# A change to a kernel

A Trainium2 kernel in raw Bass. Each change is traced through the code before it is run; then its result is given, and at the end why.

## The reference

~~~python
import numpy as np
import jax
import jax.numpy as jnp
def _softmax(x, axis=-1):
    return jax.nn.softmax(x, axis=axis)
def _gelu(x):
    return jax.nn.gelu(x, approximate=True)
def _silu(x):
    return jax.nn.silu(x)
def _sigmoid(x):
    return jax.nn.sigmoid(x)
def _layernorm(x, axis=-1, eps=1e-05):
    m = jnp.mean(x, axis=axis, keepdims=True)
    v = jnp.var(x, axis=axis, keepdims=True)
    return (x - m) / jnp.sqrt(v + eps)
def _scatter_add(tgt, idx, src, axis=0):
    return tgt.at[idx].add(src)
def _segment_sum(src, seg, n):
    return jax.ops.segment_sum(src, seg, n)
kernel_name = 'mk_adj_preln_d1_adj_r2_d9f50c'
def setup_inputs(seed: int=0):
    np.random.seed(seed)
    _w = jnp.asarray
    def _rec_inputs():
        import jax
        import jax.numpy as jnp
        _gk = jax.random.key(seed)
        x = -0.000929 + 1 * jax.random.normal(jax.random.fold_in(_gk, 1), (8192, 64), jnp.float32)
        _a = jax.random.bernoulli(jax.random.fold_in(_gk, 2), 0.000488281, (8192, 8192))
        _a = jnp.logical_or(_a, jnp.swapaxes(_a, -1, -2))
        _a = jnp.logical_or(_a, jnp.eye(8192, dtype=bool))
        _af = _a.astype(jnp.float32)
        adj = _af
        return (x, adj)
    x, adj = _rec_inputs()
    def _L0_gnn_setup():
        import jax, jax.numpy as jnp
        import numpy as np
        N = 8192
        D_IN = 64
        D_OUT = 64
        EDGE_P = 0.002
        key = jax.random.key(seed)
        kx, ka, kw = jax.random.split(key, 3)
        X = jax.random.normal(kx, (N, D_IN), dtype=jnp.float32)
        adj = (jax.random.uniform(ka, (N, N)) < EDGE_P).astype(jnp.float32)
        W = jax.random.normal(kw, (D_OUT, 2 * D_IN), dtype=jnp.float32) * (1.0 / np.sqrt(2 * D_IN))
        return {'X': X, 'adj': adj, 'W': W}
    _L0_gnn_all = _L0_gnn_setup()
    _L0_gnn_in = {k: v for k, v in _L0_gnn_all.items() if k in ('W',)}
    del _L0_gnn_all
    return {'x': x, 'adj': adj, 'L0_gnn_W': _L0_gnn_in['W']}
def reference(x, adj, L0_gnn_W):
    import jax
    import jax.numpy as jnp
    def _L0_gnn_ref(X, adj, W):
        import jax, jax.numpy as jnp
        import numpy as np
        N = 8192
        D_IN = 64
        D_OUT = 64
        EDGE_P = 0.002
        deg = jnp.sum(adj, axis=1, keepdims=True)
        nb_agg = adj @ X / jnp.maximum(deg, 1.0)
        X_cat = jnp.concatenate([X, nb_agg], axis=1)
        out = X_cat @ W.T
        return jax.nn.relu(out)
    h = jnp.maximum(_layernorm(x, axis=-1), 0.0)
    x = x + _L0_gnn_ref(h, adj, L0_gnn_W)
    return x
_drawn_inputs = setup_inputs
def setup_inputs(seed=0):
    import zlib
    import numpy as np
    out = dict(_drawn_inputs(seed))
    spreads = {}
    factors = {}
    for name, (base, spread) in spreads.items():
        noise = np.random.default_rng([zlib.crc32(name.encode()), seed]).standard_normal(out[name].shape)
        drawn = base * np.exp(spread * noise) if base else spread * noise
        out[name] = jnp.asarray(drawn.astype(out[name].dtype))
    for name, factor in factors.items():
        out[name] = (out[name] * factor).astype(out[name].dtype)
    return out
~~~

## The kernel

This version passes the check below. Lines that stand in the diff are not repeated here, as marked.

~~~python
import concourse.bass as bass
from concourse import mybir
from contextlib import ExitStack
def gnn_layer(nc: bass.Bass, x: bass.AP, adj: bass.AP, adj_parts: bass.AP, w: bass.AP, out: bass.AP):
    F32 = mybir.dt.float32
    ALU = mybir.AluOpType
    ACT = mybir.ActivationFunctionType
    AX = mybir.AxisListType
    P = 128
    D = w.shape[1]
    NT = x.shape[1] // D
    RING = adj.shape[1]
    PIECE = adj.shape[3]
    NG, _, C = out.shape
    PARTS = adj_parts.shape[0]
    PC = C // PARTS
    S = 4
    SLOTS = RING // S
    CHUNK = S * PIECE
    NP = adj.shape[0] * RING // (NG - 1)
    NCH = NP // S
    TP = NT // NP
# ... lines 23 to 28 stand in the diff
    BPC = CW // C
    MPB = C // P
# ... lines 31 to 42 stand in the diff
            return ctx.enter_context(nc.sbuf_tensor(name, shape, F32))
        def bank(name):
            return ctx.enter_context(nc.psum_tensor(name, [P, C], F32))
        def sem(name):
            return ctx.enter_context(nc.semaphore(name))
        ring = sb("ring", [P, RING * PIECE])
# ... lines 49 to 59 stand in the diff
        w2 = sb("w2", [P, P])
        neg_mean = sb("neg_mean", [P, NT])
        var = sb("var", [P, NT])
        std = sb("std", [P, NT])
        rstd = sb("rstd", [P, NT])
# ... lines 65 to 88 stand in the diff
        var_ready = sem("var_ready")
        std_ready = sem("std_ready")
        h_ready = sem("h_ready")
        x_transposed = sem("x_transposed")
# ... lines 93 to 108 stand in the diff
        def piece(j):
            return ring[:, j * PIECE:(j + 1) * PIECE]
        def slot(k):
            return ring[:, k % SLOTS * CHUNK:(k % SLOTS + 1) * CHUNK]
        def of_slot(k):
# ... lines 114 to 134 stand in the diff
                sp.dma_start(slot(k), src).then_inc(slot_landed[k % SLOTS], 16)
# ... lines 136 to 145 stand in the diff
                    sp.wait_ge(pieces_used, WHOLE + (m + 1) * S)
                    sp.wait_ge(pieces_added, WHOLE + (m + 1) * S)
                sp.dma_start(ring[:, at:at + width],
                             last_chunks[1, m][:, at % CHUNK:at % CHUNK + width]).then_inc(tail_landed[i], 16)
        @block.gpsimd
        def _(pool):
            nc.gpsimd.memset(w1[:, :], 0.0).then_inc(acc_read, 1)
# ... lines 153 to 161 stand in the diff
            act.wait_ge(w_zeroed, 1)
            for half in range(2):
                q = slice(half * D, (half + 1) * D)
                act.dma_start(w1[q, q], w[0:D, :]).then_inc(w_landed, 16)
                act.dma_start(w2[q, q], w[D:2 * D, :]).then_inc(w_landed, 16)
            def square(c):
                act.wait_ge(centred, c + 1)
                if c >= 2:
                    act.wait_ge(var_ready, c - 1)
                nc.scalar.activation(sq[:, c % 2 * CW:(c % 2 + 1) * CW], xh[:, c * CW:(c + 1) * CW],
                                     ACT.Square).then_inc(squared, 1)
            def root_of_var(c):
                act.wait_ge(var_ready, c + 1)
                nc.scalar.activation(std[:, c * CT:(c + 1) * CT], var[:, c * CT:(c + 1) * CT],
                                     ACT.Sqrt).then_inc(std_ready, 1)
            def copy_out(c, filled, banks, dst, done):
                for b in range(BPC):
                    act.wait_ge(filled, c * BPC + b + 1)
                    at = c * CW + b * C
# ... lines 181 to 186 stand in the diff
                copy_out(c, projected, p_mm, proj, proj_ready)
            x_out(0)
            square(0)
            x_out(1)
            square(1)
            root_of_var(0)
# ... lines 193 to 228 stand in the diff
        def _(dve):
            chain = [0]
            def step(ins):
                chain[0] += 1
                ins.then_inc(ln_chain, 1)
                dve.wait_ge(ln_chain, chain[0])
            def view(t, c):
                return t[:, c * CW:(c + 1) * CW].rearrange("p (t f) -> p t f", f=D)
            def over_features(t, c):
                return t[:, c * CT:(c + 1) * CT].unsqueeze(2).to_broadcast([P, CT, D])
            def centre(c):
                dve.wait_ge(x_landed[c], 16)
                m = neg_mean[:, c * CT:(c + 1) * CT]
                step(nc.vector.tensor_reduce(m, view(xh, c), AX.X, ALU.add))
                step(nc.vector.tensor_scalar(m, m, -1.0 / D, None, ALU.mult))
                dve.wait_ge(x_transposed, (c + 1) * BPC)
                nc.vector.tensor_tensor(view(xh, c), view(xh, c), over_features(neg_mean, c),
                                        ALU.add).then_inc(centred, 1)
            def variance(c):
                dve.wait_ge(squared, c + 1)
                v = var[:, c * CT:(c + 1) * CT]
                s = sq[:, c % 2 * CW:(c % 2 + 1) * CW].rearrange("p (t f) -> p t f", f=D)
                step(nc.vector.tensor_reduce(v, s, AX.X, ALU.add))
                nc.vector.tensor_scalar(v, v, 1.0 / D, EPS, ALU.mult, ALU.add).then_inc(var_ready, 1)
            def normalise(c):
                dve.wait_ge(std_ready, c + 1)
                q = slice(c * CT, (c + 1) * CT)
                step(nc.vector.reciprocal(rstd[:, q], std[:, q]))
                step(nc.vector.tensor_tensor(corr[:, q], var[:, q], rstd[:, q], ALU.mult))
                step(nc.vector.tensor_tensor(corr[:, q], corr[:, q], rstd[:, q], ALU.mult))
                step(nc.vector.tensor_scalar(corr[:, q], corr[:, q], -0.5, 1.5, ALU.mult, ALU.add))
                step(nc.vector.tensor_tensor(rstd[:, q], rstd[:, q], corr[:, q], ALU.mult))
                nc.vector.scalar_tensor_tensor(view(xh, c), view(xh, c), 0.0, over_features(rstd, c),
                                               ALU.max, ALU.mult).then_inc(h_ready, 1)
            centre(0)
            centre(1)
            variance(0)
            centre(2)
            normalise(0)
            variance(1)
            centre(3)
            normalise(1)
            variance(2)
            normalise(2)
            variance(3)
            normalise(3)
            def accumulate(to, so_far, js, before, past=0):
                for i, j in enumerate(js):
                    fresh = so_far is not acc and so_far is not lead
                    if not fresh:
                        dve.wait_ge(pieces_added, before)
# ... lines 280 to 310 stand in the diff
                dve.wait_ge(finish_chain, n * STEPS + 4)
                nc.vector.scalar_tensor_tensor(here, tmp, 0.0, here, ALU.max, ALU.add).then_inc(finished, 1)
            open_group(0, 0)
# ... lines 314 to 372 stand in the diff
            def transposes(c, src, banks, done):
                for b in range(BPC):
                    for i in range(MPB):
# ... lines 376 to 405 stand in the diff
                    pe.wait_ge(x_t_ready, (c - 1) * BPC)
                transposes(c, xh, x_banks[c % 2], x_transposed)
            for c in range(CH):
                pe.wait_ge(h_ready, c + 1)
# ... lines 410 to 498 stand in the diff
    from concourse import mybir
    from concourse.bass_utils import run_bass_kernel_spmd
    n, d = x.shape
    rows, halves, pairs, ring, pieces, parts = 128, 2, 4, 16, 32, 2
    tiles = n // rows
    groups = tiles // (halves * pairs)
    a = np.asarray(adj).reshape(rows, groups, pairs, halves, rows, tiles)
    whole = a[:, :-1].reshape(rows, groups - 1, pairs, halves, rows, pieces, tiles // pieces)
    last = a[:, -1].reshape(rows, parts, pairs // parts, halves, rows, ring, tiles // ring)
    arrays = {
        "x": np.ascontiguousarray(np.asarray(x).reshape(rows, tiles * d)),
        "adj": np.ascontiguousarray(whole.transpose(1, 5, 4, 6, 3, 2, 0)).reshape(
            (groups - 1) * pieces // ring, ring, rows, -1),
        "adj_parts": np.ascontiguousarray(last.transpose(1, 5, 4, 6, 3, 2, 0)).reshape(parts, ring, rows, -1),
        "w": np.ascontiguousarray(np.asarray(L0_gnn_W).T),
    }
    nc = bacc.Bacc("TRN2", target_bir_lowering=False, num_devices=1)
    aps = {k: nc.dram_tensor(k, v.shape, mybir.dt.from_np(v.dtype), kind="ExternalInput").ap()
           for k, v in arrays.items()}
    out = nc.dram_tensor("out", (groups, halves * d, pairs * rows), mybir.dt.float32, kind="ExternalOutput").ap()
    gnn_layer(nc, aps["x"], aps["adj"], aps["adj_parts"], aps["w"], out)
    r = run_bass_kernel_spmd(nc, [arrays], core_ids=[0])
    y = r.results[0]["out"].reshape(groups, halves, d, pairs, rows)
    return np.ascontiguousarray(y.transpose(4, 0, 3, 1, 2)).reshape(n, d)
~~~

## The check

Each version is built for the chip and then run in the instruction-level simulator with its race detector on. The run must end, and the outputs must be finite and agree with the reference within bounds. A version can fail by a data race, a semaphore race, a deadlock, NaN or inf, wrong values, a read of memory that it has not written, or a refusal by the build. The simulator fills memory that was never written with NaN and refuses most reads of bytes that still belong to an earlier tile.

## Change 1, to the kernel above

~~~diff
--- before.py
+++ after.py
@@ -23,6 +23,7 @@
     TL = NT // RING
     LEAD = 2
     DIRECT = 4
+    PART_DIRECT = 2
     CH = 4
     CT = NT // CH
     CW = CT * D
@@ -31,12 +32,15 @@
     EPS = 1e-5
     STEPS = 4
     LAST = NG - 1
+    Q4 = P // S
     def by_group(a):
-        a = a.rearrange("(g r) (j s) p c -> g (r j) (s p c)", r=NP // RING, s=S)
-        return a.rearrange("g j (q e) -> g j q e", q=P)
+        a = a.rearrange("(g r) (j a v) p c -> g (r j) v a (p c)", r=NP // RING, a=S, v=TL // TP)
+        return a.rearrange("g j v a (b e) -> g j v a b e", b=Q4)
     chunks = by_group(adj)
     chunks_ahead = by_group(adj[NP // RING:])
-    last_chunks = adj_parts.rearrange("r (j s) p c -> r j (s p c)", s=S).rearrange("r j (q e) -> r j q e", q=P)
+    last_chunks = adj_parts.rearrange("r (j a) p c -> r j (a p c)", a=S).rearrange("r j (q e) -> r j q e", q=P)
+    def chunk(of, g, k):
+        return of[g, k // 2, k % 2]
     ctx = ExitStack()
     with ctx:
         def sb(name, shape):
@@ -49,11 +53,14 @@
         acc = sb("acc", [P, PIECE])
         lead = sb("lead", [P, PIECE])
         proj = sb("proj", [P, NT * D])
-        proj_more = sb("proj_more", [P, NT * D // 2])
         h_t = sb("h_t", [P, NT * D])
         x_t = sb("x_t", [P, NT * D])
         agg_sb = sb("agg_sb", [P, C])
         tmp_sb = sb("tmp_sb", [P, C])
+        quarters_sb = sb("quarters_sb", [P, C])
+        pick = sb("pick", [P, P + D])
+        pair = sb("pair", [P, D])
+        hp_more = sb("hp_more", [P, C])
         ident = sb("ident", [P, P])
         ones = sb("ones", [P, D])
         w1 = sb("w1", [P, P])
@@ -65,24 +72,25 @@
         corr = sb("corr", [P, NT])
         xh = proj
         sq = acc
-        HALF = NT * D // 2
-        def proj_last(tile):
-            at = tile * D
-            return x_t[:, at:at + D] if at < HALF else proj_more[:, at - HALF:at - HALF + D]
         agg = bank("agg")
         deg = bank("deg")
         x_tr = [bank(f"x_tr{i}") for i in range(BPC)]
         h_tr = [bank(f"h_tr{i}") for i in range(BPC)]
         p_mm = [bank(f"p_mm{i}") for i in range(BPC)]
         x_banks = [x_tr, [agg, deg]]
-        p2_banks = [h_tr, p_mm]
         root = x_tr[0]
+        quarters = x_tr[1]
+        Q = P // 4
+        joined = h_tr[0]
+        hp = [[agg_sb, tmp_sb], [quarters_sb, hp_more]]
         x_landed = [sem(f"x_landed{c}") for c in range(CH)]
         w_landed = sem("w_landed")
         slot_landed = [sem(f"slot_landed{s}") for s in range(SLOTS)]
         w_zeroed = sem("w_zeroed")
         ident_zeroed = sem("ident_zeroed")
         consts_ready = sem("consts_ready")
+        pick_zeroed = sem("pick_zeroed")
+        pair_made = sem("pair_made")
         ln_chain = sem("ln_chain")
         centred = sem("centred")
         squared = sem("squared")
@@ -93,16 +101,18 @@
         h_transposed = sem("h_transposed")
         projected = sem("projected")
         x_t_ready = sem("x_t_ready")
+        hp_ready = sem("hp_ready")
         h_t_ready = sem("h_t_ready")
         proj_ready = sem("proj_ready")
-        projected_last = sem("projected_last")
-        proj_last_ready = sem("proj_last_ready")
         pieces_used = sem("pieces_used")
         pieces_added = sem("pieces_added")
         acc_read = sem("acc_read")
         finished = sem("finished")
+        quarters_read = sem("quarters_read")
+        deg_ready = sem("deg_ready")
         root_ready = sem("root_ready")
         agg_read = sem("agg_read")
+        joined_ready = sem("joined_ready")
         finish_chain = sem("finish_chain")
         out_stored = sem("out_stored")
         block = ctx.enter_context(nc.Block())
@@ -114,21 +124,22 @@
             return range(k % SLOTS * S, k % SLOTS * S + S)
         def landed(g, k):
             return g * (16 * NCH // SLOTS) + 16 * (k // SLOTS + 1)
-        TAIL = ([(2 * i * PIECE, 2 * PIECE) for i in range(4)] + [(i * PIECE, PIECE) for i in range(8, RING - 1)]
-                + [((RING - 1) * PIECE, PIECE // 2), ((RING - 1) * PIECE + PIECE // 2, PIECE // 4),
-                   ((RING - 1) * PIECE + 3 * PIECE // 4, PIECE // 4)])
+        HALF, QUARTER = PIECE // 2, PIECE // 4
+        TAIL = ([(2 * i * PIECE, 2 * PIECE) for i in range(4)] + [(i * PIECE, PIECE) for i in range(8, RING - 2)]
+                + [((RING - 2) * PIECE + i * HALF, HALF) for i in range(3)]
+                + [((RING - 1) * PIECE + i * QUARTER, QUARTER) for i in range(2, 4)])
         tail_landed = [sem(f"tail_landed{i}") for i in range(len(TAIL))]
-        PART_DIRECT = (11, 12)
-        TAIL_DIRECT = (7, 8)
-        CLOSED = RING - 4
+        TAIL_DIRECT = (6, 7)
+        CLOSED = 8
         WHOLE = LAST * NP
-        FOLDED = WHOLE + RING + CLOSED + 7
+        FOLDS = 2 * (RING - CLOSED) - 2
+        FOLDED = WHOLE + RING + CLOSED + FOLDS + 1
         @block.sync
         def _(sp):
             for c in range(CH):
                 sp.dma_start(xh[:, c * CW:(c + 1) * CW], x[:, c * CW:(c + 1) * CW]).then_inc(x_landed[c], 16)
             for k in range(SLOTS):
-                sp.dma_start(slot(k), chunks[0, k]).then_inc(slot_landed[k], 16)
+                sp.dma_start(slot(k), chunk(chunks, 0, k)).then_inc(slot_landed[k], 16)
             def reload(g, k, src):
                 sp.wait_ge(pieces_used, g * NP + (k + 1) * S)
                 sp.wait_ge(pieces_added, g * NP + (k + 1) * S)
@@ -136,10 +147,10 @@
             with sp.Fori(0, LAST - 1) as g:
                 for k in range(NCH):
                     ahead = k + SLOTS
-                    reload(g, k, chunks[g, ahead] if ahead < NCH else chunks_ahead[g, ahead - NCH])
+                    reload(g, k, chunk(chunks, g, ahead) if ahead < NCH else chunk(chunks_ahead, g, ahead - NCH))
             for k in range(NCH):
                 ahead = k + SLOTS
-                reload(LAST - 1, k, chunks[LAST - 1, ahead] if ahead < NCH else last_chunks[0, ahead - NCH])
+                reload(LAST - 1, k, chunk(chunks, LAST - 1, ahead) if ahead < NCH else last_chunks[0, ahead - NCH])
             for i, (at, width) in enumerate(TAIL):
                 m = at // CHUNK
                 if at % CHUNK == 0:
@@ -153,9 +164,23 @@
             nc.gpsimd.memset(w2[:, :], 0.0).then_inc(w_zeroed, 1)
             nc.gpsimd.memset(ones[:, :], 1.0).then_inc(finished, 1)
             nc.gpsimd.memset(ident[:, :], 0.0).then_inc(ident_zeroed, 1)
+            nc.gpsimd.memset(pick[:, :], 0.0).then_inc(pick_zeroed, 1)
+            nc.gpsimd.memset(pair[:, :], 0.0).then_inc(pair_made, 1)
             pool.wait_ge(ident_zeroed, 1)
             nc.gpsimd.affine_select(out=ident[:, :], in_=ident[:, :], compare_op=ALU.not_equal, fill=1.0, base=0,
                                     pattern=[[-1, P]], channel_multiplier=1).then_inc(consts_ready, 1)
+            pool.wait_ge(pick_zeroed, 1)
+            for i in range(4):
+                pool.wait_ge(consts_ready, 2 * i + 1)
+                nc.gpsimd.memset(pick[i * Q:i * Q + 1, i // 2 * D:(i // 2 + 1) * D], 1.0).then_inc(consts_ready, 1)
+                pool.wait_ge(consts_ready, 2 * i + 2)
+                nc.gpsimd.memset(pick[i * Q:i * Q + 1, P:P + D], 1.0).then_inc(consts_ready, 1)
+            for i in range(2):
+                pool.wait_ge(pair_made, i + 1)
+                if i == 0:
+                    pool.wait_ge(consts_ready, 9)
+                nc.gpsimd.affine_select(out=pair[:, :], in_=pair[:, :], compare_op=ALU.not_equal, fill=1.0,
+                                        base=-i * D, pattern=[[-1, D]], channel_multiplier=1).then_inc(pair_made, 1)
         @block.scalar
         def _(act):
             act.wait_ge(acc_read, 1)
@@ -181,6 +206,15 @@
                     nc.scalar.copy(dst[:, at:at + C], banks[b][:, :]).then_inc(done, 1)
             def x_out(c):
                 copy_out(c, x_transposed, x_banks[c % 2], x_t, x_t_ready)
+            def hp_out(c):
+                if c >= 2:
+                    act.wait_ge(projected, (c - 1) * BPC)
+                for b in range(BPC):
+                    act.wait_ge(h_transposed, c * BPC + b + 1)
+                    for v in range(2):
+                        src = h_tr[b][:, :].rearrange("f (a v b s) -> f v a b s", a=2, v=2, s=S)[:, v]
+                        dst = hp[c % 2][v][:, :].rearrange("f (s a b) -> f a b s", s=S, a=S)[:, 2 * b:2 * b + 2]
+                        nc.scalar.copy(dst, src).then_inc(hp_ready, 1)
             def h_out(c):
                 copy_out(c, h_transposed, h_tr, h_t, h_t_ready)
             def p_out(c):
@@ -193,36 +227,44 @@
             square(2)
             x_out(2)
             root_of_var(1)
+            hp_out(0)
             h_out(0)
             p_out(0)
             x_out(3)
             square(3)
             root_of_var(2)
+            hp_out(1)
             h_out(1)
             p_out(1)
             root_of_var(3)
+            hp_out(2)
             h_out(2)
             p_out(2)
+            hp_out(3)
             h_out(3)
             p_out(3)
-            def copy_aggregate(used, n, width):
+            def copy_aggregate(used):
                 act.wait_ge(pieces_used, used)
-                nc.scalar.copy(agg_sb[:, 0:width], agg[:, 0:width]).then_inc(agg_read, 1)
-                act.wait_ge(finished, n + 2)
+                nc.scalar.copy(agg_sb[:, :], agg[:, :]).then_inc(agg_read, 1)
+            def copy_quarters(n):
+                act.wait_ge(acc_read, n + 2)
+                nc.scalar.copy(quarters_sb[:, :], quarters[:, :]).then_inc(quarters_read, 1)
             with act.Fori(0, LAST - 1) as g:
-                copy_aggregate(g * NP + NP, g, C)
+                copy_aggregate(g * NP + NP)
+                copy_quarters(g)
+                act.wait_ge(finished, g + 2)
                 act.dma_start(out[g], x_t[:, bass.ts(g, C)]).then_inc(out_stored, 16)
-            act.wait_ge(out_stored, 16 * (LAST - 1))
-            for f in range(CH * BPC):
-                act.wait_ge(projected_last, f + 1)
-                at = f * C
-                dst = x_t[:, at:at + C] if at < HALF else proj_more[:, at - HALF:at - HALF + C]
-                nc.scalar.copy(dst, p2_banks[f // 2 % 2][f % 2][:, :]).then_inc(proj_last_ready, 1)
-            copy_aggregate(WHOLE, LAST - 1, C)
+            copy_aggregate(WHOLE)
+            copy_quarters(LAST - 1)
+            act.wait_ge(finished, LAST + 1)
             act.dma_start(out[LAST - 1], x_t[:, (LAST - 1) * C:LAST * C]).then_inc(out_stored, 16)
-            copy_aggregate(WHOLE + RING, LAST, PC)
+            copy_aggregate(WHOLE + RING)
+            copy_quarters(LAST)
+            act.wait_ge(finished, LAST + 2)
             act.dma_start(out[LAST][:, 0:PC], x_t[:, LAST * C:LAST * C + PC]).then_inc(out_stored, 16)
-            copy_aggregate(WHOLE + 2 * RING, LAST + 1, PC)
+            copy_quarters(LAST + 1)
+            copy_aggregate(WHOLE + 2 * RING)
+            act.wait_ge(finished, LAST + 3)
             act.dma_start(out[LAST][:, PC:C], x_t[:, LAST * C + PC:NG * C]).then_inc(out_stored, 16)
             act.wait_ge(out_stored, 16 * (LAST + PARTS))
         @block.vector
@@ -280,31 +322,32 @@
                     grown = 1 + fresh + (past if i == len(js) - 1 else 0)
                     nc.vector.tensor_tensor(to[:, :], so_far[:, :], piece(j), ALU.add).then_inc(pieces_added, grown)
                     before, so_far = before + grown, to
-            def open_group(g, before):
-                for k in range(LEAD):
+            def open_group(g, before, chunks_led=LEAD):
+                for k in range(chunks_led):
                     dve.wait_ge(slot_landed[k % SLOTS], landed(g, k))
                     if k == 0:
                         accumulate(lead, piece(0), of_slot(0)[1:], before)
                     else:
                         accumulate(lead, lead, of_slot(k), before + k * S)
-            def rest_of_group(g, before):
-                for k in range(LEAD, NCH):
-                    if k == DIRECT:
+            def rest_of_group(g, before, first=LEAD, end=NCH, direct=DIRECT):
+                for k in range(first, end):
+                    if k == direct:
                         continue
                     dve.wait_ge(slot_landed[k % SLOTS], landed(g, k))
-                    if k == LEAD:
+                    if k == first:
                         dve.wait_ge(acc_read, g + 1)
-                    accumulate(acc, lead if k == LEAD else acc, of_slot(k), before + k * S,
-                               past=S if k == DIRECT - 1 else 0)
-            def finish(n, width, columns):
+                    accumulate(acc, lead if k == first else acc, of_slot(k), before + k * S,
+                               past=S if k + 1 == direct else 0)
+            def finish(n, columns, aggregated, ready):
+                width = columns.stop - columns.start if isinstance(columns, slice) else C
                 tmp, here = tmp_sb[:, 0:width], x_t[:, columns]
-                dve.wait_ge(acc_read, n + 2)
+                dve.wait_ge(deg_ready, n + 1)
                 nc.vector.tensor_scalar(tmp, deg[:, 0:width], 1.0, None, ALU.max).then_inc(finish_chain, 1)
                 dve.wait_ge(finish_chain, n * STEPS + 1)
                 nc.vector.reciprocal(tmp, tmp).then_inc(finish_chain, 1)
                 dve.wait_ge(finish_chain, n * STEPS + 2)
-                dve.wait_ge(agg_read, n + 1)
-                nc.vector.tensor_tensor(tmp, agg_sb[:, 0:width], tmp, ALU.mult).then_inc(finish_chain, 1)
+                dve.wait_ge(*ready)
+                nc.vector.tensor_tensor(tmp, aggregated[:, 0:width], tmp, ALU.mult).then_inc(finish_chain, 1)
                 dve.wait_ge(finish_chain, n * STEPS + 3)
                 dve.wait_ge(root_ready, n + 1)
                 nc.vector.tensor_tensor(tmp, tmp, root[:, 0:width], ALU.add).then_inc(finish_chain, 1)
@@ -314,59 +357,45 @@
             with dve.Fori(0, LAST - 1) as g:
                 rest_of_group(g, g * NP)
                 open_group(g + 1, g * NP + NP)
-                finish(g, C, bass.ts(g, C))
+                finish(g, bass.ts(g, C), agg_sb, (agg_read, g + 1))
             rest_of_group(LAST - 1, (LAST - 1) * NP)
-            open_group(LAST, WHOLE)
-            finish(LAST - 1, C, slice((LAST - 1) * C, LAST * C))
-            done, so_far = WHOLE + LEAD * S, lead
-            for m in range(LEAD, SLOTS):
-                dve.wait_ge(slot_landed[m], landed(LAST, m))
-                if m == LEAD:
-                    dve.wait_ge(acc_read, LAST + 1)
-                for j in of_slot(m):
-                    if j in PART_DIRECT:
-                        continue
-                    past = len(PART_DIRECT) if j + 1 == PART_DIRECT[0] else 0
-                    accumulate(acc, so_far, [j], done, past)
-                    done, so_far = done + 1 + past, acc
+            open_group(LAST, WHOLE, 1)
+            finish(LAST - 1, slice((LAST - 1) * C, LAST * C), agg_sb, (agg_read, LAST))
+            rest_of_group(LAST, WHOLE, first=1, end=SLOTS, direct=PART_DIRECT)
+            done = WHOLE + RING
             dve.wait_ge(tail_landed[0], 16)
             accumulate(lead, piece(0), [1], done)
             dve.wait_ge(tail_landed[1], 16)
             accumulate(lead, lead, [2, 3], done + 2)
-            finish(LAST, PC, slice(LAST * C, LAST * C + PC))
-            done, so_far = done + 4, lead
+            finish(LAST, slice(LAST * C, LAST * C + PC), joined, (joined_ready, 1))
+            done += 4
+            dve.wait_ge(tail_landed[2], 16)
+            dve.wait_ge(acc_read, LAST + 2)
+            accumulate(acc, lead, [4], done)
+            accumulate(acc, acc, [5], done + 1, past=len(TAIL_DIRECT))
+            done += 2 + len(TAIL_DIRECT)
+            assert done == WHOLE + RING + CLOSED
+            half = lead[:, 0:HALF]
             for i, (at, width) in enumerate(TAIL):
-                here = [j for j in range(at // PIECE, (at + width) // PIECE) if j not in TAIL_DIRECT]
-                if not here or not 4 <= here[0] < CLOSED:
+                if at < CLOSED * PIECE or width < HALF:
                     continue
                 dve.wait_ge(tail_landed[i], 16)
-                if so_far is lead:
-                    dve.wait_ge(acc_read, LAST + 2)
-                past = len(TAIL_DIRECT) if here[-1] + 1 == TAIL_DIRECT[0] else 0
-                accumulate(acc, so_far, here, done, past)
-                done, so_far = done + len(here) + past, acc
-            assert done == WHOLE + RING + CLOSED
-            half = lead[:, 0:PIECE // 2]
-            quarter, other = lead[:, 0:PIECE // 4], lead[:, PIECE // 4:PIECE // 2]
-            for i, (at, width) in enumerate(TAIL):
-                if at < CLOSED * PIECE or width < PIECE // 2:
-                    continue
-                dve.wait_ge(tail_landed[i], 16)
-                for first in range(at, at + width, PIECE // 2):
-                    mine = ring[:, first:first + PIECE // 2]
+                for first in range(at, at + width, HALF):
                     if first == CLOSED * PIECE:
                         continue
                     if done == WHOLE + RING + CLOSED:
-                        before = ring[:, first - PIECE // 2:first]
+                        before = ring[:, first - HALF:first]
                     else:
                         before = half
                         dve.wait_ge(pieces_added, done)
-                    nc.vector.tensor_tensor(half, before, mine, ALU.add).then_inc(pieces_added, 1)
+                    nc.vector.tensor_tensor(half, before, ring[:, first:first + HALF],
+                                            ALU.add).then_inc(pieces_added, 1)
                     done += 1
             dve.wait_ge(pieces_added, done)
-            nc.vector.tensor_tensor(quarter, quarter, other, ALU.add).then_inc(pieces_added, 1)
+            nc.vector.tensor_tensor(lead[:, 0:QUARTER], lead[:, 0:QUARTER], lead[:, QUARTER:HALF],
+                                    ALU.add).then_inc(pieces_added, 1)
             assert done + 1 == FOLDED
-            finish(LAST + 1, PC, slice(LAST * C + PC, NG * C))
+            finish(LAST + 1, slice(LAST * C + PC, NG * C), joined, (joined_ready, 2))
         @block.tensor
         def _(pe):
             pe.wait_ge(consts_ready, 1)
@@ -376,30 +405,78 @@
                         at = c * CW + (b * MPB + i) * P
                         last = nc.tensor.transpose(banks[b][:, i * P:(i + 1) * P], src[:, at:at + P], ident[:, :])
                     last.then_inc(done, 1)
-            by_chunk = h_t[:, :].rearrange("k (m q s) -> k m q s", q=P, s=S)
-            by_last = h_t[:, :].rearrange("k (m a u b s) -> k m a u b s", a=S, u=TL // 2, s=S, b=P // S)
             def project(c):
+                pe.wait_ge(hp_ready, 2 * BPC * (c + 1))
+                if c == 0:
+                    pe.wait_ge(w_landed, 64)
                 for b in range(BPC):
-                    pe.wait_ge(h_t_ready, c * BPC + b + 1)
                     if c >= 1:
                         pe.wait_ge(proj_ready, (c - 1) * BPC + b + 1)
                     for i in range(MPB):
-                        m, s = divmod((c * BPC + b) * MPB + i, S)
-                        last = nc.tensor.matmul(p_mm[b][:, i * P:(i + 1) * P], by_chunk[:, m, :, s], w2[:, :],
-                                                start=True, stop=True)
+                        s, v = divmod(b * MPB + i, 2)
+                        last = nc.tensor.matmul(p_mm[b][:, i * P:(i + 1) * P], hp[c % 2][v][:, s * P:(s + 1) * P],
+                                                w2[:, :], start=True, stop=True)
                     last.then_inc(projected, 1)
-            def project_last():
-                for f in range(CH * BPC):
-                    if f >= 4:
-                        pe.wait_ge(proj_last_ready, f - 3)
-                    for i in range(MPB):
-                        j, u = divmod(f * MPB + i, TL // 2)
-                        m, s = divmod(j, S)
-                        for a in range(S):
-                            last = nc.tensor.matmul(
-                                p2_banks[f // 2 % 2][f % 2][a * P // S:(a + 1) * P // S, i * P:(i + 1) * P],
-                                by_last[:, m, a, u, :, s], w2[:, :], start=True, stop=True)
-                    last.then_inc(projected_last, 1)
+            def proj_of(tile):
+                return proj[:, tile * D:(tile + 1) * D]
+            def aggregate(k, i):
+                at = slot(k)[:, i * PIECE:(i + 1) * PIECE].rearrange("p (t h c) -> p t h c", t=TP, h=2)
+                for t in range(TP):
+                    for half in range(2):
+                        last = nc.tensor.matmul(agg[half * D:(half + 1) * D, :],
+                                                proj_of((k // 2 * S + i) * TL + k % 2 * TP + t), at[:, t, half, :],
+                                                start=(k == i == t == 0),
+                                                stop=(k == NCH - 1 and i == S - 1 and t == TP - 1))
+                return last
+            def aggregate_part(at, width):
+                tiles = width * TL // PIECE
+                for t in range(tiles):
+                    tile = at * TL // PIECE + t
+                    last = nc.tensor.matmul(agg[tile % 2 * D:(tile % 2 + 1) * D, :], proj_of(tile),
+                                            ring[:, at + t * C:at + (t + 1) * C],
+                                            start=(tile < 2), stop=(tile >= NT - 2))
+                return last
+            def degrees(src, first=False, final=False):
+                tiles = src.shape[1] // (2 * C)
+                at = src.rearrange("p (t h c) -> p t h c", t=tiles, h=2)
+                for t in range(tiles):
+                    for half in range(2):
+                        i = 2 * half + t % 2
+                        last = nc.tensor.matmul(quarters[i * Q:(i + 1) * Q, :], ones[:, 0:Q], at[:, t, half, :],
+                                                start=(first and t < 2), stop=(final and t >= tiles - 2))
+                return last
+            def degrees_part(src, first=False, final=False):
+                tiles = src.shape[1] // C
+                for t in range(tiles):
+                    i = t % 4
+                    last = nc.tensor.matmul(quarters[i * Q:(i + 1) * Q, :], ones[:, 0:Q], src[:, t * C:(t + 1) * C],
+                                            start=(first and t < 4), stop=(final and t >= tiles - 4))
+                return last
+            def add_quarters(n):
+                pe.wait_ge(quarters_read, n + 1)
+                return nc.tensor.matmul(deg[:, :], pick[:, 0:P], quarters_sb[:, :], start=True, stop=True)
+            def add_quarters_part(n):
+                pe.wait_ge(quarters_read, n + 1)
+                for half in range(2):
+                    last = nc.tensor.matmul(deg[half * D:(half + 1) * D, 0:PC], pick[:, P:P + D],
+                                            quarters_sb[:, half * PC:(half + 1) * PC], start=True, stop=True)
+                return last
+            def degrees_on(src):
+                for t in range(src.shape[1] // C):
+                    for half in range(2):
+                        at = t * C + half * PC
+                        last = nc.tensor.matmul(deg[half * D:(half + 1) * D, 0:PC], ones[:, :], src[:, at:at + PC],
+                                                start=False, stop=True, skip_group_check=True)
+                return last
+            def join(n):
+                pe.wait_ge(agg_read, n + 1)
+                for half in range(2):
+                    last = nc.tensor.matmul(joined[half * D:(half + 1) * D, 0:PC], pair[:, :],
+                                            agg_sb[:, half * PC:(half + 1) * PC], start=True, stop=True)
+                last.then_inc(joined_ready, 1)
+            def root_term(columns, width):
+                nc.tensor.matmul(root[:, 0:width], w1[:, :], h_t[:, columns], start=True,
+                                 stop=True).then_inc(root_ready, 1)
             for c in range(CH):
                 pe.wait_ge(x_landed[c], 16)
                 if c >= 2:
@@ -410,89 +487,83 @@
                 if c >= 1:
                     pe.wait_ge(h_t_ready, c * BPC)
                 transposes(c, xh, h_tr, h_transposed)
-                if c == 0:
-                    pe.wait_ge(w_landed, 64)
                 project(c)
-            pe.wait_ge(x_t_ready, CH * BPC)
+                if c == 1:
+                    pe.wait_ge(x_t_ready, CH * BPC)
+                    pe.wait_ge(slot_landed[0], landed(0, 0))
+                    aggregate(0, 0)
+                if c == 2:
+                    aggregate(0, 1)
+            for i in range(2, S):
+                last = aggregate(0, i)
+            last.then_inc(pieces_used, S)
             pe.wait_ge(proj_ready, CH * BPC)
-            def aggregate(src, tiles, first, weights, width):
-                at = src.rearrange("p (t h c) -> p t h c", t=tiles, h=2)
-                for t in range(tiles):
-                    for half in range(2):
-                        last = nc.tensor.matmul(agg[half * D:(half + 1) * D, 0:width], weights(first + t),
-                                                at[:, t, half, :], start=(first + t == 0), stop=(first + t == NT - 1))
-                return last
-            def degrees(src, tiles, width, first=False, final=False):
-                at = src.rearrange("p (t h c) -> p t h c", t=tiles, h=2)
-                for t in range(tiles):
-                    for half in range(2):
-                        last = nc.tensor.matmul(deg[half * D:(half + 1) * D, 0:width], ones[:, :], at[:, t, half, :],
-                                                start=(first and t == 0), stop=(final and t == tiles - 1))
-                return last
-            def proj_whole(tile):
-                return proj[:, tile * D:(tile + 1) * D]
             def whole_chunk(g, k):
                 pe.wait_ge(slot_landed[k % SLOTS], landed(g, k))
                 if k == DIRECT:
                     pe.wait_ge(finished, g + 1)
-                    for i, j in enumerate(of_slot(k)):
-                        degrees(piece(j), TP, C, first=(i == 0))
-                aggregate(slot(k), S * TP, k * S * TP, proj_whole, C).then_inc(pieces_used, S)
-            def close(sums, width, tiles, columns):
-                pe.wait_ge(pieces_added, sums)
-                nc.tensor.matmul(root[:, 0:width], w1[:, :], h_t[:, columns], start=True,
-                                 stop=True).then_inc(root_ready, 1)
-                degrees(acc[:, :], tiles, width, final=True).then_inc(acc_read, 1)
-            whole_chunk(0, 0)
+                    degrees(slot(k), first=True)
+                for i in range(S):
+                    last = aggregate(k, i)
+                last.then_inc(pieces_used, S)
             with pe.Fori(0, LAST - 1) as g:
                 for k in range(1, NCH):
                     whole_chunk(g, k)
                 pe.wait_ge(agg_read, g + 1)
-                whole_chunk(g + 1, 0)
-                close(g * NP + NP, C, TP, bass.ts(g, C))
+                pe.wait_ge(slot_landed[0], landed(g + 1, 0))
+                for i in range(S):
+                    last = aggregate(0, i)
+                    if i == S - 2:
+                        root_term(bass.ts(g, C), C)
+                        pe.wait_ge(pieces_added, g * NP + NP)
+                        degrees(acc[:, :], final=True).then_inc(acc_read, 1)
+                last.then_inc(pieces_used, S)
+                add_quarters(g).then_inc(deg_ready, 1)
             for k in range(1, NCH):
                 whole_chunk(LAST - 1, k)
-                if k == DIRECT:
-                    project_last()
-            pe.wait_ge(proj_last_ready, CH * BPC)
             pe.wait_ge(agg_read, LAST)
             for m in range(SLOTS):
                 pe.wait_ge(slot_landed[m], landed(LAST, m))
-                for j in of_slot(m):
-                    if j in PART_DIRECT:
-                        if j == PART_DIRECT[0]:
-                            pe.wait_ge(finished, LAST + 1)
-                        degrees(piece(j), TL, PC, first=(j == PART_DIRECT[0]))
-                    last = aggregate(piece(j), TL, j * TL, proj_last, PC)
+                if m == PART_DIRECT:
+                    pe.wait_ge(finished, LAST + 1)
+                    degrees_part(slot(m), first=True)
+                for i in range(S):
+                    last = aggregate_part(m * CHUNK + i * PIECE, PIECE)
+                    if m == 0 and i == S - 2:
+                        root_term(slice((LAST - 1) * C, LAST * C), C)
+                        pe.wait_ge(pieces_added, WHOLE)
+                        degrees(acc[:, :], final=True).then_inc(acc_read, 1)
                 last.then_inc(pieces_used, S)
                 if m == 0:
-                    close(WHOLE, C, TP, slice((LAST - 1) * C, LAST * C))
+                    add_quarters(LAST - 1).then_inc(deg_ready, 1)
             pe.wait_ge(agg_read, LAST + 1)
             for i, (at, width) in enumerate(TAIL):
                 pe.wait_ge(tail_landed[i], 16)
-                src = ring[:, at:at + width]
-                tiles = width * TL // PIECE
-                if at // PIECE in TAIL_DIRECT and width == PIECE:
-                    degrees(src, tiles, PC)
-                if width == 2 * PIECE and at // PIECE + 1 in TAIL_DIRECT:
-                    pe.wait_ge(finished, LAST + 2)
-                    degrees(src[:, PIECE:2 * PIECE], TL, PC, first=True)
-                if width < PIECE // 2:
-                    if i == len(TAIL) - 1:
-                        degrees(src, tiles, PC)
-                        pe.wait_ge(pieces_added, FOLDED)
-                        degrees(lead[:, 0:PIECE // 4], TL // 4, PC, final=True).then_inc(acc_read, 1)
-                    else:
-                        degrees(src, tiles, PC)
-                last = aggregate(src, tiles, at * TL // PIECE, proj_last, PC)
+                if at == TAIL_DIRECT[0] * PIECE:
+                    degrees_part(ring[:, at:at + width], first=True)
+                if width == QUARTER:
+                    degrees_on(ring[:, at:at + width])
+                if i == len(TAIL) - 1:
+                    pe.wait_ge(pieces_added, FOLDED)
+                    degrees_on(lead[:, 0:QUARTER]).then_inc(deg_ready, 1)
+                last = aggregate_part(at, width)
                 if i == 0:
-                    close(WHOLE + RING, PC, TL, slice(LAST * C, LAST * C + PC))
+                    pe.wait_ge(finished, LAST + 1)
+                    root_term(slice(LAST * C, LAST * C + PC), PC)
+                    pe.wait_ge(pieces_added, WHOLE + RING)
+                    degrees_part(acc[:, :], final=True).then_inc(acc_read, 1)
+                if i == 1:
+                    add_quarters_part(LAST).then_inc(deg_ready, 1)
+                    join(LAST)
                 if at == CLOSED * PIECE:
                     pe.wait_ge(pieces_added, WHOLE + RING + CLOSED)
-                    degrees(acc[:, :], TL, PC)
-                    nc.tensor.matmul(root[:, 0:PC], w1[:, :], h_t[:, LAST * C + PC:NG * C], start=True,
-                                     stop=True).then_inc(root_ready, 1)
+                    degrees_part(acc[:, :], final=True).then_inc(acc_read, 1)
+                    pe.wait_ge(finished, LAST + 2)
+                    root_term(slice(LAST * C + PC, NG * C), PC)
+                if at == (CLOSED + 1) * PIECE:
+                    add_quarters_part(LAST + 1)
             last.then_inc(pieces_used, RING)
+            join(LAST + 1)
 def kernel(x, adj, L0_gnn_W):
     import numpy as np
     import concourse.bacc as bacc
~~~

### Trace

1. The hunks in order.
- Constants: adds `PART_DIRECT = 2` and `Q4 = 32`. `by_group` now yields `g j v a b e`, read through `chunk(of, g, k)`.
- Buffers: drops `proj_more`, adds `quarters_sb`, `pick`, `pair`, `hp_more`. `quarters` aliases `x_tr[1]`, `joined` aliases `h_tr[0]`, and `hp` reuses `agg_sb` and `tmp_sb`.
- Semaphores: adds `pick_zeroed`, `pair_made`, `hp_ready`, `quarters_read`, `deg_ready`, `joined_ready`; drops the two for `proj_last`.
- Tail: new `TAIL`, `CLOSED = 8`, `FOLDS`, `FOLDED`; the whole groups' loads go through `chunk`.
- Pool: fills `pick` and `pair`.
- ACT: adds `hp_out`, `copy_quarters`, and a new order of copies and stores.
- DVE: `open_group`, `rest_of_group` and `finish` take parameters; the fold loop is rewritten.
- PE: one projection, early aggregates, degrees by quarter, `add_quarters`, `join`, `root_term`.

2. Shapes. NT=64, NG=8, RING=16, PIECE=2048, C=512, PC=256, CHUNK=8192, NP=32, NCH=8, TP=2, TL=4, CW=1024, BPC=2, MPB=4.

SBUF bytes per partition: ring 131072; acc and lead 16384; proj, h_t and x_t 49152; agg_sb, tmp_sb, quarters_sb and hp_more 8192; pick 768; pair 256; ident 512; ones 256; w1 and w2 1024; five statistics 1280. The sum is 208896, below the limit of about 212,800 and below the old total of 211968. PSUM stays at 8 banks.

3. Does the new chunk layout agree with the projection? `of[g, k // 2, k % 2]` is [4, 32, 8192]. Partition 32a+b receives group piece (k//2)*8+2a+v, rows 4b+s, hence tile 16(k//2)+4a+2v+t.

`hp_out` splits bank b into `(a v b s)` and places a at 2b..2b+1, with column s*128+a*32+b. `project` uses `s, v = divmod(b * MPB + i, 2)`, so the result lands at tile slot 16c+4s+2v+t. `aggregate` reads `(k // 2 * S + i) * TL + k % 2 * TP + t`, for example k=5, i=1, t=0: (8+1)*4+2=38 = 32+4+2. The two agree, and `aggregate_part` counts (4m+i)*4+t over the same order. The destination `slot(k)` is [128, 8192] against a three-dimensional source of equal element count. The Trainium skill does not say whether the builder demands equal shapes; a small doubt about refusal remains.

4. `hp` reuse. `hp_out(0)` takes `hp_ready` to 4 and `hp_out(3)` to 16, and `project(c)` waits for 4(c+1). `hp_out(2)` overwrites pair 0 after `projected` >= 2, which is chunk 0. `h_tr` is rewritten only after `hp_ready` and `h_t_ready` were met. The early `aggregate(0, 0)` at c=1 needs proj slots 0 and 1; `project(1)` already waited for `proj_ready` 2. Its bank `agg` was copied out by x_out(3), covered by `x_t_ready` 8. `h_t` for the last chunk is no longer waited for directly, but `proj_ready` 8 comes from later ACT copies on a strict FIFO engine, so it follows.

5. Degrees in whole groups. `i = 2 * half + t % 2` writes quadrant i with 32 columns of `ones`, whose memset is covered by `finished` >= 1. The first two t values carry start, one per quadrant, so no quadrant's bits are cleared midway. `pick[:, 0:P]` has ones at rows 0 and 32 for the first 64 columns and at rows 64 and 96 for the rest, giving the right sum. In the parts, i = t % 4 and `pick[:, P:P+D]` adds all four. Values are correct once `pick` is filled.

6. Who orders the filling of `pick`? Pool zeroes it (`pick_zeroed` 1). Eight memsets follow, `consts_ready` going 1 to 9, each waiting for the preceding value. The only readers are `add_quarters` and `add_quarters_part` on PE. They wait for `quarters_read`, which ACT increments after `acc_read`.

The PE block opens with `pe.wait_ge(consts_ready, 1)`, satisfied by the `ident` select and issued before any of the eight memsets. The rest of PE was searched for `consts_ready`, `pick_zeroed` and `pair_made`: none appears.

7. Could another engine carry the order to PE? Pool's increments after `pick` is filled are `consts_ready` 9 and `pair_made` 2 and 3. ACT waits on Pool through `acc_read` 1 and `w_zeroed` 1, both issued earlier. PE sees `finished` 1 from the `ones` memset and DVE sees `acc_read` 1 from the `w1` memset, both also earlier. SP waits on `pieces_used` and `pieces_added` only. Pool itself waits for nothing those engines produce. Every omitted line of the blocks falls within a printed hunk, so no unseen wait can supply the edge.

Thus the Pool memset of `pick[0:1, 0:64]` and the PE read in `add_quarters(0)` are unordered. In time the memsets probably finish far earlier, yet engines run independently and synchronise only through semaphores, as the Trainium skill's architecture overview states.

8. `pair` has the same gap. Two selects raise `pair_made` to 2 and 3. Pool's second iteration waits for 2, and nobody waits for 3. `join(LAST)` waits for `agg_read` only, then reads `pair[:, :]` as weights. This is a second unordered pair, met later.

9. Remaining places.
- Tail: 4 doubles, 6 singles, 3 halves and 2 quarters, 15 entries. Folds: 12+3 halves less the first give 14 = `FOLDS`; `FOLDED` is one more.
- The DVE count to WHOLE+16+8 is 4 (pieces 0..3), then 1, then 1+2 past: 8, as asserted.
- `deg_ready` reaches LAST+1 at `add_quarters_part(LAST)` and LAST+2 at the last `degrees_on`; `finish(n)` waits for n+1.
- `degrees_on` accumulates onto columns started by `add_quarters_part(LAST + 1)`. The previous reader of `deg` is covered by `finished` LAST+2 at the `CLOSED` entry.
- `joined` is rewritten by `join(LAST + 1)` after the same wait.
- No cycle of waits was found: `copy_quarters(g)` needs `acc_read` g+2, which PE gives before it waits for `quarters_read`.

10. Weighing. Sums, layouts and counters hold. The unordered Pool writes and PE reads of `pick`, then of `pair`, exist on every schedule. Values would likely be right in simulated time, so the race detector is what should object first, at `add_quarters(0)`. A refusal over the three-dimensional DMA source is a lesser possibility. The forecast is a data race on `pick`.

Verdict before the run: it fails with a data race (chance of passing: 7 in 100).

### Result

The version failed with a data race.

~~~text
RaceCondition: Single-core race (core 0)
READ(pick) without proper synchronization with prior op WRITE(pick) which is Pool instruction #13, but this READ is only synchronized with Pool instructions through #12.
Prior Instruction I-204 :  PL Memset wait:S[consts_ready]>=1 out=[dt.float32@pick_set:[[192, 1], [1, 64]]] mode=Const constant=1065353216  update:S[consts_ready]++1
Current Instruction I-1129 :  PE Matmult wait:S[quarters_read]>=R[PE_tmp_1008] out=[dt.float32@deg_set:[[512, 128], [1, 512]]] in=[dt.float32@quarters_sb_set:[[512, 128], [1, 512]], dt.float32@pick_set:[[192, 128], [1, 128]]] start_tensor_calc=True stop_tensor_calc=True tile_size=(128, 128) tile_position=(0, 0)  update:S[deg_ready]++1
~~~

## Trying a fix

Steps 6 and 7 of the trace found this fault. PE's Matmult I-1129 waits on `quarters_read` and reads `pick`; Pool's Memset I-204, Pool instruction #13, is the write it is not ordered after, since PE is synchronized only through #12. PE needs `consts_ready` 9 and, for the same slip in step 8, `pair_made` 3.

~~~diff
--- before.py
+++ after.py
@@ -499,4 +499,6 @@
             last.then_inc(pieces_used, S)
             pe.wait_ge(proj_ready, CH * BPC)
+            pe.wait_ge(consts_ready, 9)
+            pe.wait_ge(pair_made, 3)
             def whole_chunk(g, k):
                 pe.wait_ge(slot_landed[k % SLOTS], landed(g, k))
~~~

Both waits stand before every `add_quarters`, `add_quarters_part` and `join`. The counts are reachable: one select and eight memsets give 9, one memset and two selects give 3. Pool chains each increment behind the preceding one and waits for nothing from PE, so neither a deadlock nor an uncounted racing increment should arise. No buffer is added. The remaining risk is a later race or a wrong value in the rewritten tail that this error hid. Chance of passing: 87 in 100.

The patched version passed the check.

The pass confirms that the two waits close the `pick` race and that the check finds no other fault; the patched version was not run on a chip. It is a cure: PE now waits for the last Pool write of each constant. No run tested `pe.wait_ge(pair_made, 3)` alone. Given up is a little freedom: both waits stand before `whole_chunk(0, 1)`, whose matmuls read neither constant, so these too are held until Pool has finished.

## Why change 1 failed

The deciding rule is that a read on one engine needs a chain of semaphores from another engine's write. The Trainium skill's architecture overview says that engines synchronise only through semaphores.

On a chip nothing orders the pair either, so stale weights are permitted and would give wrong degrees. A whole group of work lies between them, so actual damage is unlikely; not run. The failing kernel's predecessor had no `pick` or `pair`; its only selected constant, `ident`, was covered by the wait for 1.

The trace in hindsight. Steps 6 and 7 decided it, and both hold.

The run settles the doubt left in step 3: the build accepted the chunk DMA whose source has three dimensions. The gap on `pair` in step 8 is not named by the message, so it is a likely second race by the code alone. The patched version closes it with `pe.wait_ge(pair_made, 3)`. That version's pass also agrees with the layouts and counts of steps 3, 5 and 9.

To carry over. When a change adds constants that another engine builds in several steps, check that each reader is ordered, by its own wait or through other waits, after the last write of the bytes that it reads; a wait for an earlier value of the same semaphore covers only the earlier writes.
